# A change to a kernel

A Trainium2 kernel in raw Bass. Each change is traced through the code before it is run; then its result is given, and at the end why.

## The inputs

From the reference program:

~~~python
kernel_name = 'mk_adj_preln_d4_adj_r2_1ae990'
~~~

The reference program's inputs, by name, type and shape:

~~~text
x: float32 [1354, 256]
adj: int32 [1354, 1354]
L0_gnn_W: float32 [256, 256]
L1_gnn_W1: float32 [8, 256, 64]
L1_gnn_a1: float32 [8, 128]
L1_gnn_Wo: float32 [512, 256]
L1_gnn_ao: float32 [512]
L1_gnn_lin1_w: float32 [256, 512]
L1_gnn_lin1_b: float32 [512]
L1_gnn_lin2_w: float32 [512, 256]
L1_gnn_lin2_b: float32 [256]
L2_gnn_in_W: float32 [256, 256]
L2_gnn_in_b: float32 [256]
L2_gnn_out_W: float32 [256, 256]
L2_gnn_out_b: float32 [256]
L2_gnn_r_W: float32 [256, 768]
L2_gnn_r_b: float32 [256]
L2_gnn_z_W: float32 [256, 768]
L2_gnn_z_b: float32 [256]
L2_gnn_h_W: float32 [256, 768]
L2_gnn_h_b: float32 [256]
L2_gnn_o1_W: float32 [256, 256]
L2_gnn_o1_b: float32 [256]
L2_gnn_o2_W: float32 [256, 256]
L2_gnn_o2_b: float32 [256]
L3_gnn_W: float32 [256, 256]
L3_gnn_a: float32 [64]
L3_gnn_gamma: float32 [256]
L3_gnn_beta: float32 [256]
~~~

## The kernel

This version passes the check below. Parts that the changes do not touch are left out, as marked.

~~~python
import concourse.bass as bass
from concourse import mybir
from contextlib import ExitStack
F32 = mybir.dt.float32
F32R = mybir.dt.float32r
F16 = mybir.dt.float16
I32 = mybir.dt.int32
ALU = mybir.AluOpType
ACT = mybir.ActivationFunctionType
AX = mybir.AxisListType
RMAX = bass.bass_isa.ReduceOp.max
N, D = 1354, 256
NT = (N + 127) // 128
# ... lines 14 to 19 stand in the diff
        self.nc, self.ctx, self.tag, self.sems = nc, ctx, tag, []
    def sb(self, name, shape, dt):
        return self.ctx.enter_context(self.nc.sbuf_tensor(f"{self.tag}_{name}", shape, dt))
    def ps(self, name, shape, dt):
        return self.ctx.enter_context(self.nc.psum_tensor(f"{self.tag}_{name}", shape, dt))
    def sem(self, name):
        self.sems.append(self.nc.alloc_semaphore(f"{self.tag}_{name}"))
        return self.sems[-1]
    def block(self):
        self.ctx.callback(self.clear)
        return self.ctx.enter_context(self.nc.Block())
    def clear(self):
        self.nc.clear_and_free_semaphores(self.sems)
        self.nc.all_engine_barrier()
class Chain:
    def __init__(self, eng, sem):
        self.eng, self.sem, self.n = eng, sem, 0
    def done(self, ins):
        self.n += 1
        ins.then_inc(self.sem, 1)
    def wait(self):
        self.eng.wait_ge(self.sem, self.n)
    def step(self, ins):
        self.done(ins)
        self.wait()
def load_graph(nc, g, x_dram, adj_dram):
    with ExitStack() as ctx:
        s = Scope(nc, ctx, "load")
        NS = 3
        stage = s.sb("stage", [128, NS, N], I32)
        tp8 = [s.ps(f"tp8_{i}", [128, 8, 128], F16) for i in range(2)]
        tp3 = [s.ps(f"tp3_{i}", [128, NT - 8, 128], F16) for i in range(2)]
        arrived = [s.sem(f"arrived{i}") for i in range(NS)]
        x_in, cleared, ident_ok, even_ok, odd_ok, pad_ok = (
            s.sem(k) for k in ("x_in", "cleared", "ident_ok", "even_ok", "odd_ok", "pad_ok"))
        few = s.sb("few", [128, 3], F32)
        deg = [s.ps(f"deg{i}", [128, 512], F32) for i in range(3)]
        one16 = s.sb("one16", [128, 128], F16)
        turned, out8, out3, deg_mm, v = (s.sem(k) for k in ("turned", "out8", "out3", "deg_mm", "v"))
        block = s.block()
        def rows(t):
            return 128 if t < NT - 1 else TAIL
        @block.sync
        def _(sp):
            for t in range(NT):
                if t >= NS:
                    u = t - NS
                    sp.wait_ge(even_ok if u % 2 == 0 else odd_ok, u // 2 + 1)
                sp.dma_start(stage[0:rows(t), t % NS, :],
                             adj_dram[t * 128:t * 128 + rows(t), :]).then_inc(arrived[t % NS], 16)
        @block.gpsimd
        def _(pool):
            fills = [(g.A[:, :, N:NP], 0.0), (g.A[64:128, NT - 1, 0:N], 0.0), (g.x[64:128, NT - 1, :], 0.0),
                     (g.ident[:, :], 0.0), (g.ident16[:, :], 0.0), (g.ones[:, :], 1.0), (one16[:, :], 1.0)]
            for n, (region, value) in enumerate(fills):
                pool.memset(region, value).then_inc(cleared, 1)
                pool.wait_ge(cleared, n + 1)
            for m in (g.ident, g.ident16):
                pool.affine_select(out=m[:, :], in_=m[:, :], compare_op=ALU.not_equal, fill=1.0, base=0,
                                   pattern=[[-1, 128]], channel_multiplier=1).then_inc(ident_ok, 1)
            pool.wait_ge(ident_ok, 2)
            pool.tensor_copy(g.A[:, NT - 1, N:NP], g.ident16[:, TAIL:128]).then_inc(pad_ok, 1)
        def convert(eng, copy, t, ok):
            if t == NT - 1:
                eng.wait_ge(cleared, 7)
            eng.wait_ge(arrived[t % NS], 16 * (t // NS + 1))
            copy(g.A[0:rows(t), t, 0:N], stage[0:rows(t), t % NS, :]).then_inc(ok, 1)
        @block.scalar
        def _(act):
            act.dma_start(g.x[:, 0:NT - 1, :],
                          x_dram[0:(NT - 1) * 128, :].rearrange("(t p) f -> p t f", p=128)).then_inc(x_in, 16)
            act.wait_ge(cleared, 3)
            act.dma_start(g.x[0:TAIL, NT - 1, :], x_dram[(NT - 1) * 128:N, :]).then_inc(x_in, 16)
            for r in range(NT):
                if r % 2 == 1:
                    convert(act, lambda o, i: act.activation(o, i, ACT.Copy), r, odd_ok)
                if r >= 1:
                    act.wait_ge(turned, r)
                    act.activation(g.AT[:, 8:NT, (r - 1) * 128:r * 128], tp3[(r - 1) % 2][:, :, :],
                                   ACT.Copy).then_inc(out3, 1)
# ... lines 100 to 104 left out
        def _(dve):
# ... lines 106 to 114 left out
            for c, (a, w) in enumerate(CHV):
# ... lines 116 to 120 left out
        def _(pe):
# ... lines 122 to 135 left out
            for c, (a, w) in enumerate(CHV):
# ... lines 137 to 149 left out
def layernorm_relu(nc, g, tag, loads=()):
    with ExitStack() as ctx:
# ... lines 152 to 157 left out
        tp = [s.ps(f"tp{i}", [128, 2, 256], F32) for i in range(3)]
# ... lines 159 to 164 left out
        def _(dve):
# ... lines 166 to 177 left out
            for n, (a, k) in enumerate(pairs):
# ... lines 179 to 189 left out
        def _(pe):
            for n, (a, k) in enumerate(pairs):
# ... lines 192 to 199 left out
def cosine_attention(nc, g, wT):
    with ExitStack() as outer:
# ... lines 202 to 204 left out
        with ExitStack() as ctx:
# ... lines 206 to 209 left out
            bank = [s.ps(f"bank{i}", [128, 512], F32) for i in range(4)]
# ... lines 211 to 252 left out
def cosine_long(nc, g, wh, nsq):
    with ExitStack() as ctx:
# ... lines 255 to 258 left out
        diag = s.sb("diag", [128, NT, 128], F16)
        pt = [s.sb(f"pt{c}", [128, NT, CH[c][1]], F32) for c in range(3)]
        rsum = s.sb("rsum", [128, NT], F32)
        cosb = [s.ps(f"cosb{i}", [128, 512], F32) for i in range(4)]
        ag = [s.ps(f"ag{i}", [128, 512], F32) for i in range(4)]
# ... lines 264 to 274 left out
        def _(pe):
# ... lines 276 to 284 left out
            def cosines(c):
                a, w = CH[c]
                for t in range(NT):
# ... lines 288 to 290 left out
                    for q, (p, r) in enumerate(((0, 0), (0, 1), (1, 0))):
# ... lines 292 to 295 left out
            def add_up(c):
                for r in range(CH[c][0] // 128, (CH[c][0] + CH[c][1]) // 128):
                    if r >= 4:
                        pe.wait_ge(agg_out, r - 3)
                    off = r * 128 - CH[c][0]
                    for t in range(NT):
                        pe.wait_ge(pt_ok, NT * c + t + 1)
                        mm = pe.matmul(ag[r % 4][:, 0:D + 1], pt[c][:, t, off:off + 128], wh[:, t, :],
# ... lines 304 to 312 left out
        def _(act):
# ... lines 314 to 318 left out
            for c in range(3):
                w = CH[c][1]
# ... lines 321 to 325 left out
        def _(dve):
# ... lines 327 to 354 left out
            for c, (a, w) in enumerate(CH):
                for t in range(NT):
# ... lines 357 to 364 left out
                    for n, (lo, hi, m) in enumerate(pieces):
# ... lines 366 to 373 left out
def cosine_short(nc, g, wT, wh):
    with ExitStack() as ctx:
# ... lines 376 to 380 left out
        diag = s.sb("diag", [128, NT, 128], F16)
# ... lines 382 to 386 left out
        bank = [s.ps(f"bank{i}", [128, 512], F32) for i in range(8)]
# ... lines 388 to 397 left out
        def _(pe):
            for n, (m, c) in enumerate(blocks):
                a, w = CH[c]
# ... lines 401 to 416 left out
            for c, (a, w) in enumerate(CH):
# ... lines 418 to 423 left out
            for t in range(NT):
                for c, (a, w) in enumerate(CH):
# ... lines 426 to 442 left out
        def _(act):
            for n, (m, c) in enumerate(blocks):
                a, w = CH[c]
# ... lines 446 to 453 left out
            for c, (a, w) in enumerate(CH):
# ... lines 455 to 465 left out
        def _(dve):
# ... lines 467 to 482 left out
            for t in range(NT):
# ... lines 484 to 489 left out
                for c, (a, w) in enumerate(CH):
# ... lines 491 to 503 left out
def gat(nc, g, tag, inT, KT, space, H, O, val):
    w = space[:, 0:KT * H * O].rearrange("p (k o) -> p k o", o=H * O)
    ab = space[:, KT * H * O:(KT + 2) * H * O].rearrange("p (k o) -> p k o", o=H * O)
    with ExitStack() as ctx:
# ... lines 508 to 514 left out
        b.row = [s.sb(f"row{p}", [H, NP], F32R) for p in range(2)]
# ... lines 516 to 527 left out
def gat_prelude(nc, g, tag, inT, KT, w, ab, H, O, b):
    HO, V1 = H * O, O + 1
    val, wa = b.val, b.wa
    with ExitStack() as ctx:
# ... lines 532 to 546 left out
        sb_ = [s.ps(f"sb{i}", [128, 512], F32) for i in range(3)]
        ag = [s.ps(f"ag{i}", [128, 512], F32) for i in range(5)]
# ... lines 549 to 555 left out
        def _(pe):
# ... lines 557 to 566 left out
            for c, (a, wd) in enumerate(CH):
                for k in range(KT):
                    mm = pe.matmul(sb_[c][0:2 * H, 0:wd], wa[:, k, :], inT[:, k, a:a + wd],
# ... lines 570 to 584 left out
        def _(act):
# ... lines 586 to 599 left out
            for c, (a, wd) in enumerate(CH):
                ps = sb_[c][0:H, 0:wd]
                act.activation(ps, ps, ACT.Relu, bias=dcol[:, 0:1]).then_inc(relu_ok, 1)
                act.wait_ge(relu_ok, c + 1)
                act.activation(rowf[:, a:a + wd], ps, ACT.Exp, scale=-0.8).then_inc(exp_ok, 1)
            act.wait_ge(exp_ok, 3)
            act.activation(b.row[0][:, :], rowf[:, :], ACT.Copy).then_inc(hi_ok, 1)
# ... lines 607 to 610 left out
        def _(dve):
            c_ = Chain(dve, v)
            def peak(t):
                dve.wait_ge(val_ok, t + 1)
                for n, op in enumerate((ALU.max, ALU.min)):
                    dve.tensor_reduce(peaks[:, n, t:t + 1], vals[:, t, :, 0:O], axis=AX.XY, op=op).then_inc(peak_ok, 1)
            for n in range(2):
                for k in range(KT):
                    q = (n * KT + k) % 2
                    if n * KT + k >= 2:
                        dve.wait_ge(wa_ok, n * KT + k - 1)
                    c_.step(dve.tensor_tensor(prod[:, q, :], w[:, k, :], ab[:, n, :], ALU.mult))
                    dve.tensor_reduce(wa[:, k, n * H:(n + 1) * H], prod[:, q, :].rearrange("p (h o) -> p h o", h=H),
                                      axis=AX.X, op=ALU.add).then_inc(wa_ok, 1)
            if H > 1:
                vals = val[:, :, :].rearrange("p t (h o) -> p t h o", o=V1)
                c_.done(dve.memset(vals[:, :, :, O], 1.0))
                for t in range(early - 1):
                    peak(t)
            for c, (a, wd) in enumerate(CHV):
                dve.wait_ge(sd_mm, c + 1)
                ps = sb_[c][0:2 * H, 0:wd]
                c_.done(dve.tensor_reduce(tops[:, 0, c:c + 1], ps, axis=AX.X, op=ALU.max))
                c_.done(dve.tensor_reduce(tops[:, 1, c:c + 1], ps, axis=AX.X, op=ALU.min))
            c_.wait()
            c_.done(dve.tensor_reduce(top[:, 0:1], tops[:, 0, :], axis=AX.X, op=ALU.max))
            c_.step(dve.tensor_reduce(top[:, 1:2], tops[:, 1, :], axis=AX.X, op=ALU.min))
            c_.step(dve.tensor_tensor(top[:, 1:2], top[:, 0:1], top[:, 1:2], ALU.subtract))
            c_.step(dve.tensor_scalar(dtop[:, 0, :], g.ident[0:2 * H, 0:2 * H], top[:, 0:1], None, ALU.mult))
            dve.tensor_scalar(dtop[:, 1, :], g.ident[0:2 * H, 0:2 * H], top[:, 1:2], None,
                              ALU.mult).then_inc(top_ok, 1)
            dve.wait_ge(topb_mm, 1)
            dve.wait_ge(dn_mm, 1)
            c_.step(dve.tensor_copy(topb[:, :], ag[1][:, 0:4 * H]))
            c_.step(dve.tensor_copy(b.sd[:, :, :], ag[0][:, 0:NT * 2 * H].rearrange("p (t h) -> p t h", h=2 * H)))
            tb = topb[:, H:2 * H].unsqueeze(1).broadcast_to([128, NT, H])
            if H > 1:
                c_.step(dve.tensor_tensor(sn[:, :, :], b.sd[:, :, 0:H], tb, ALU.add))
                dve.tensor_scalar(sn[:, :, :], sn[:, :, :], 0.0, None, ALU.max).then_inc(dn_ok, 1)
            dve.tensor_tensor(dn[:, :, :], b.sd[:, :, H:2 * H], tb, ALU.subtract).then_inc(dn_ok, 1)
            c_.step(dve.tensor_tensor(dt[:, :], topb[0:H, H:2 * H], g.ident[0:H, 0:H], ALU.mult))
            dve.tensor_reduce(dcol[:, :], dt[:, :], axis=AX.X, op=ALU.add).then_inc(dcol_ok, 1)
            if H == 1:
                dve.wait_ge(f_ok, 2)
                for t in range(NT):
                    dve.wait_ge(wh_mm, t + 1)
                    c_.done(dve.tensor_copy(val[:, t, O:V1], b.f[:, t, 0, :]))
                    dve.tensor_tensor(val[:, t, 0:O], ag[2 + t % 3][:, 0:O], b.f[:, t, 0, :].broadcast_to([128, O]),
                                      ALU.mult).then_inc(val_ok, 1)
            else:
                for t in range(early - 1, NT):
                    peak(t)
                dve.wait_ge(peak_ok, 2 * NT)
                c_.done(dve.tensor_reduce(absmax[:, 0:1], peaks[:, 0, :], axis=AX.X, op=ALU.max))
                c_.step(dve.tensor_reduce(absmax[:, 1:2], peaks[:, 1, :], axis=AX.X, op=ALU.min))
                dve.scalar_tensor_tensor(out=absmax[:, 0:1], in0=absmax[:, 1:2], scalar=-1.0, in1=absmax[:, 0:1],
                                         op0=ALU.mult, op1=ALU.max).then_inc(max_ok, 1)
                dve.wait_ge(f_ok, 4)
                c_.step(dve.tensor_scalar(b.f[:, :, :, :], b.f[:, :, :, :], SCALE16, None, ALU.mult))
                dve.wait_ge(max_mm, 1)
                c_.step(dve.tensor_reduce(whmax[:, 0:1], ag[0][0:1, 0:128], axis=AX.X, op=ALU.max))
                c_.step(dve.tensor_scalar(whmax[:, 1:2], whmax[:, 0:1], WH_LOW, None, ALU.is_ge))
                c_.step(dve.tensor_scalar(whmax[:, 2:3], whmax[:, 0:1], WH_HIGH, None, ALU.is_le))
                c_.step(dve.tensor_tensor(whmax[:, 1:2], whmax[:, 1:2], whmax[:, 2:3], ALU.mult))
            c_.step(dve.tensor_reduce(ok[:, 0:1], topb[:, 3 * H:4 * H], axis=AX.X, op=ALU.max))
            c_.step(dve.tensor_scalar(ok[:, 0:1], ok[:, 0:1], SPREAD16 if H > 1 else SPREAD, None, ALU.is_le))
            c_.step(dve.tensor_scalar(ok[:, 1:2], g.fewest[:, 0:1], 0.5, None, ALU.is_gt))
            if H > 1:
                c_.step(dve.tensor_tensor(ok[0:1, 0:1], ok[0:1, 0:1], whmax[:, 1:2], ALU.mult))
            c_.step(dve.tensor_tensor(g.near[:, :], ok[0:1, 0:1], ok[0:1, 1:2], ALU.mult))
            dve.wait_ge(hi_ok, 1)
            c_.step(dve.tensor_tensor(b.row[1][:, :], rowf[:, :], b.row[0][:, :].bitcast(F32), ALU.subtract))
def hold(eng, sem, value, passed):
    eng.wait_ge(sem, value)
    eng.sem_inc(passed, 1)
def head_pairs(eng, H, body):
    with eng.Fori(0, H // 2 - 1) as pair:
        body(pair * 2, 0, 2)
        body(pair * 2 + 1, 1, 2)
    body(H - 2, 0, 1)
    body(H - 1, 1, 0)
# ... lines 692 to 701 stand in the diff
        sel = [s.sb(f"sel{e}", [H, 128], F32R) for e in range(2)]
# ... lines 703 to 711 stand in the diff
                               "agg_out", "sum_ok", "val_ok", "passed"))
        block = s.block()
        @block.sync
        def _(sp):
            sp.sem_inc(passed, 1)
# ... lines 717 to 733 stand in the diff
                        a, k = groups[n]
# ... lines 735 to 745 stand in the diff
                                               vv[e][:, t, 4:6, :], start=False, stop=t == NT - 1)
                        mm.then_inc(agg_mm, 1)
            head_pairs(pe, H, head)
        @block.gpsimd
        def _(pool):
            pool.sem_inc(agg_out, NG)
            pool.sem_inc(val_ok, 2)
            def select(h, e):
                src = g.ident[0:H, h:h + 1] if isinstance(h, int) else g.ident[0:H, bass.ds(h, 1)]
                pool.tensor_copy(sel[e][:, :], src.broadcast_to([H, 128])).then_inc(sel_ok, 1)
            def values(h, e):
                pool.tensor_tensor(vf[:, :, :, :],
                                   val[:, :, bass.ds(h * V1, V1)].unsqueeze(2).broadcast_to([128, NT, 2, V1]),
                                   b.f[:, :, :, bass.ds(h, 1)].broadcast_to([128, NT, 2, V1]),
                                   ALU.mult).then_inc(vf_ok, 1)
                pool.wait_ge(vhi_ok, h + 1)
                pool.tensor_tensor(vv[e][:, :, 1:6:4, :], vf[:, :, :, :], vv[e][:, :, 0:5:4, :],
                                   ALU.subtract).then_inc(vlo_ok, 1)
            def total(h, e):
                pool.wait_ge(val_ok, h + 2)
                pool.wait_ge(agg_out, NG * h + NG + NG)
                pool.tensor_tensor(both[:, :, :, :], parts[e][:, :, 0:4:2, :], parts[e][:, :, 1:4:2, :],
                                   ALU.add).then_inc(sum_ok, 1)
                hold(pool, sum_ok, 2 * h + 1, passed)
                pool.tensor_tensor(both[:, :, 0, :], both[:, :, 0, :],
                                   b.ri[:, :, bass.ds(h, 1)].broadcast_to([128, NT, V1]), ALU.mult).then_inc(sum_ok, 1)
                hold(pool, sum_ok, 2 * h + 2, passed)
                pool.tensor_tensor(val[:, :, bass.ds(h * V1, V1)], both[:, :, 0, :], both[:, :, 1, :],
                                   ALU.add).then_inc(val_ok, 1)
            select(0, 0)
            values(0, 0)
            select(1, 1)
            hold(pool, vlo_ok, 1, passed)
# ... lines 779 to 785 stand in the diff
                    hold(pool, vlo_ok, h + 2, passed)
                    hold(pool, val_ok, h + 3, passed)
                    values(h + 2, e)
            head_pairs(pool, H, head)
        @block.scalar
        def _(act):
            def high(h, e):
                act.wait_ge(vf_ok, h + 1)
                act.activation(vv[e][:, :, 0:5:4, :], vf[:, :, :, :], ACT.Copy).then_inc(vhi_ok, 1)
            def negate(h, e):
                act.wait_ge(vlo_ok, h + 1)
                act.activation(vv[e][:, :, 2:4, :], vv[e][:, :, 4:6, :], ACT.Copy, scale=-1.0).then_inc(vneg_ok, 1)
            high(0, 0)
# ... lines 799 to 825 stand in the diff
def gat_one_head(nc, g, tag, O, b):
    V1 = O + 1
    NB = 4
    with ExitStack() as ctx:
        s = Scope(nc, ctx, tag)
        sel = s.sb("sel", [1, 128], F32R)
        row = g.hT[:, :, :].rearrange("p f i -> p (f i)")[:, 0:3 * 512].rearrange("p (c i) -> p c i", i=512)
        pt = [s.sb(f"pt{c}", [128, NT, CH[c][1]], F32) for c in range(3)]
        sb_ = [s.ps(f"sb{i}", [128, 512], F32) for i in range(3)]
        ag = [s.ps(f"ag{i}", [128, 512], F32) for i in range(NB)]
        sel_ok, s_mm, row_ok, pt_ok, agg_mm, agg_out, sp_passed = (
            s.sem(k) for k in ("sel_ok", "s_mm", "row_ok", "pt_ok", "agg_mm", "agg_out", "sp_passed"))
        block = s.block()
        @block.sync
        def _(sp):
            sp.sem_inc(sp_passed, 1)
        @block.gpsimd
        def _(pool):
            pool.tensor_copy(sel[:, :], g.ones[0:1, :]).then_inc(sel_ok, 1)
        @block.tensor
        def _(pe):
            pe.wait_ge(sel_ok, 1)
            for c, (a, wd) in enumerate(CH):
                pe.matmul(sb_[c][:, 0:wd], sel[:, :], b.row[0][:, a:a + wd], start=True, stop=False)
                pe.matmul(sb_[c][:, 0:wd], sel[:, :], b.row[1][:, a:a + wd], start=False, stop=True).then_inc(s_mm, 1)
            for r in range(NT):
                c = r // 4
                if r >= NB:
                    pe.wait_ge(agg_out, r - NB + 1)
                for t in range(NT):
                    if r % 4 == 0:
                        pe.wait_ge(pt_ok, NT * c + t + 1)
                    mm = pe.matmul(ag[r % NB][:, 0:V1], pt[c][:, t, (r % 4) * 128:(r % 4 + 1) * 128], b.val[:, t, :],
                                   start=t == 0, stop=t == NT - 1)
                mm.then_inc(agg_mm, 1)
        @block.scalar
        def _(act):
            for c, (a, wd) in enumerate(CH):
                act.wait_ge(s_mm, c + 1)
                act.activation(row[:, c, 0:wd], sb_[c][:, 0:wd], ACT.Copy).then_inc(row_ok, 1)
            for r in range(NT):
                act.wait_ge(agg_mm, r + 1)
                act.activation(g.sums1[:, r, :], ag[r % NB][:, 0:V1], ACT.Copy).then_inc(agg_out, 1)
        @block.vector
        def _(dve):
            for c, (a, wd) in enumerate(CH):
                dve.wait_ge(row_ok, c + 1)
                for t in range(NT):
                    dve.scalar_tensor_tensor(out=pt[c][:, t, :], in0=row[:, c, 0:wd], scalar=b.hj[:, t, 0:1],
                                             in1=g.AT[:, t, a:a + wd], op0=ALU.max, op1=ALU.mult).then_inc(pt_ok, 1)
NEG = -9e15
def gat_rowwise(nc, g, tag, inT, KT, w, H, O, b):
    V1, HO = O + 1, H * O
    val = b.val
    with ExitStack() as ctx:
        s = Scope(nc, ctx, tag)
        wab = s.sb("wab", [128, KT, 128], F32)
        vh = s.sb("vh", [128, NT, V1], F32)
        drow = s.sb("drow", [128, NP], F32)
        e = s.sb("e", [128, NP], F32)
        bias = s.sb("bias", [128, NP], F32)
        p = s.sb("p", [128, NP], F32)
        pT = s.sb("pT", [128, NT, 128], F32)
        neg, total, inv = (s.sb(k, [128, 1], F32) for k in ("neg", "total", "inv"))
        bank = [s.ps(f"bank{i}", [128, 512], F32) for i in range(8)]
        wh_mm, val_ok, copied, d_mm, d_ok, v, sc_ok, p_ok, pn_ok, t_mm, t_ok, a_mm, a_ok, passed = (
            s.sem(k) for k in ("wh_mm", "val_ok", "copied", "d_mm", "d_ok", "v", "sc_ok", "p_ok", "pn_ok",
                               "t_mm", "t_ok", "a_mm", "a_ok", "passed"))
        block = s.block()
        @block.sync
        def _(sp):
            sp.sem_inc(passed, 1)
        @block.gpsimd
        def _(pool):
            pool.memset(p[:, N:NP], 0.0).then_inc(copied, 1)
            pool.wait_ge(copied, 1)
            pool.wait_ge(val_ok, NT)
            pool.sem_inc(a_ok, 1)
            with pool.Fori(0, H) as h:
                pool.wait_ge(a_ok, NT * h + 1)
                pool.sem_inc(passed, 1)
# ... lines 907 to 909 left out
        def _(pe):
# ... lines 911 to 917 left out
            with pe.Fori(0, H) as h:
                pe.wait_ge(copied, 2 * h + 3)
                for c, (a, wd) in enumerate(CH):
                    for k in range(KT):
                        mm = pe.matmul(bank[2 + c][:, 0:wd], wab[:, k, :], inT[:, k, a:a + wd],
# ... lines 923 to 935 left out
        def _(act):
            with act.Fori(0, H) as h:
                for r in range(NT):
                    act.wait_ge(sc_ok, NT * h + r + 1)
                    act.activation(p[:, 0:N], e[:, 0:N], ACT.Exp, bias=neg[:, 0:1],
                                   accum_out=total[:, 0:1]).then_inc(p_ok, 1)
                    act.wait_ge(a_mm, NT * h + r + 1)
                    act.sem_inc(passed, 1)
# ... lines 944 to 946 left out
        def _(dve):
# ... lines 948 to 956 left out
            with dve.Fori(0, H) as h:
                for c, (a, wd) in enumerate(CH):
                    dve.wait_ge(d_mm, 3 * h + c + 1)
                    dve.tensor_copy(drow[:, a:a + wd], bank[2 + c][:, 0:wd]).then_inc(d_ok, 1)
                dve.wait_ge(d_ok, 3 * h + 3)
                for r in range(NT):
# ... lines 963 to 972 left out
                    dve.tensor_reduce(neg[:, :], e[:, 0:N], axis=AX.X, op=ALU.max).then_inc(v, 1)
                    dve.wait_ge(v, base + 5)
                    dve.tensor_scalar(neg[:, :], neg[:, :], -1.0, None, ALU.mult).then_inc(sc_ok, 1)
# ... lines 976 to 984 left out
def normalise_elu(nc, g, tag, raw, H, O, outT, loads=()):
    HO, V1 = H * O, O + 1
    F = HO // 128
    with ExitStack() as ctx:
# ... lines 989 to 991 left out
        tp = [s.ps(f"tp{i}", [128, F, 128], F32) for i in range(3)]
        v, neg_ok, exp_ok, y_ok, turned, out = (s.sem(k) for k in ("v", "neg_ok", "exp_ok", "y_ok", "turned", "out"))
# ... lines 994 to 996 left out
        def _(dve):
# ... lines 998 to 1008 left out
            for t in range(NT):
# ... lines 1010 to 1014 left out
                dve.tensor_scalar(e[:, b, :], xn[:, b, :], 0.0, None, ALU.min).then_inc(neg_ok, 1)
# ... lines 1016 to 1019 left out
        def _(act):
            for t in range(NT + 1):
                if t < NT:
                    act.wait_ge(neg_ok, t + 1)
# ... lines 1024 to 1037 left out
def mlp(nc, g, tag, inT, weights, func, check_symmetry=False):
    w1, b1, w2, b2 = weights
    F = w2.shape[1]
    with ExitStack() as ctx:
        s = Scope(nc, ctx, tag)
        z = s.sb("z", [128, F, NP], F32)
        bank = [s.ps(f"bank{i}", [128, 512], F32) for i in range(8)]
# ... lines 1045 to 1047 left out
        if check_symmetry:
            diff = s.sb("diff", [128, NT, N], F16)
# ... lines 1050 to 1056 left out
        def _(pe):
            for n, (c, m) in enumerate(blocks):
                a, w = CH[c]
# ... lines 1060 to 1074 left out
        def _(act):
            for n, (c, m) in enumerate(blocks):
                a, w = CH[c]
# ... lines 1078 to 1097 left out
def gated_network(nc, g, d, tag, sides):
    with ExitStack() as ctx:
# ... lines 1100 to 1103 left out
        nm = [s.sb(f"nm{i}", [128, NT, D], F16) for i in range(2)]
        gate_weights(nc, g, d, tag, sides, gw, bw, deg, nm)
        gated_steps(nc, g, tag, sides, gw, bw, deg, nm)
def gate_weights(nc, g, d, tag, sides, gw, bw, deg, nm):
    with ExitStack() as ctx:
# ... lines 1109 to 1115 left out
        dlhs = s.sb("dlhs", [128, 2, 6], F16)
        dl1 = s.sb("dl1", [1, 6], F16)
        one16 = s.sb("one16", [1, 512], F16)
# ... lines 1119 to 1122 left out
        bank = [s.ps(f"bank{i}", [128, 512], F32) for i in range(8)]
# ... lines 1124 to 1127 left out
        HALF = 3 * D // 2
# ... lines 1129 to 1132 left out
        def _(sp):
            for i, name in enumerate(("in_W", "out_W")):
                sp.dma_start(win[:, i, :, :], d[name].rearrange("(k p) o -> p k o", p=128)).then_inc(w_in, 16)
            for i, name in enumerate(("r_WT", "z_WT", "h_WT")):
                sp.dma_start(wst[:, :, i * D:(i + 1) * D],
                             d[name].rearrange("(k p) o -> p k o", p=128)).then_inc(w_in, 16)
            for i, name in enumerate(("in_b", "out_b")):
                sp.dma_start(bcol[:, i, :], d[name]).then_inc(w_in, 16)
            for i, name in enumerate(("r_b", "z_b", "h_b")):
# ... lines 1142 to 1162 left out
        def _(pe):
            pe.wait_ge(lhs_ok, 13)
            for c, (a, w) in enumerate(CHV):
# ... lines 1166 to 1189 left out
            for n, (side, k, half) in enumerate(prods):
# ... lines 1191 to 1193 left out
                for i, (sd, o) in enumerate(terms):
# ... lines 1195 to 1199 left out
        def _(act):
# ... lines 1201 to 1206 left out
            for n, (side, k, half) in enumerate(prods):
# ... lines 1208 to 1211 left out
        def _(dve):
# ... lines 1213 to 1215 left out
            for q, (a, w) in enumerate(CHV):
# ... lines 1217 to 1226 left out
            for half in range(2):
                cols = slice(half * HALF, (half + 1) * HALF)
                ps = bank[4 + half][0:6, 0:HALF]
                dve.wait_ge(b_mm, half + 1)
                c.step(dve.tensor_copy(bhi[:, cols], ps))
                c.step(dve.tensor_tensor(blo[:, cols], ps, bhi[:, cols].bitcast(F32), ALU.subtract))
# ... lines 1233 to 1235 left out
            for n, (side, k, half) in enumerate(prods):
# ... lines 1237 to 1240 left out
def gated_steps(nc, g, tag, sides, gw, bw, deg, nm):
# ... lines 1242 to 1245 left out
    with ExitStack() as ctx:
# ... lines 1247 to 1252 left out
        sums = [s.ps(f"sums{i}", [128, 512], F32) for i in range(2)]
        gate = [s.ps(f"gate{i}", [128, 512], F32) for i in range(6)]
# ... lines 1255 to 1263 left out
        number = {u: n for n, u in enumerate(uses)}
# ... lines 1265 to 1278 left out
        def _(pe):
# ... lines 1280 to 1309 left out
            def gates(step, c, turn_last_chunk):
                a, w = CHV[c]
                G = 3 * step + c
# ... lines 1313 to 1317 left out
                pe.wait_ge(st_lo, G + 1)
                for m in range(6):
                    pe.wait_ge(gate_out, 6 * G + m + 1)
# ... lines 1321 to 1327 left out
                pe.wait_ge(rs_lo, G + 1)
# ... lines 1329 to 1361 left out
        def _(act):
# ... lines 1363 to 1372 left out
            def state_high(step, c):
                a, w = CHV[c]
                G = 3 * step + c
                act.wait_ge(rz_mm, 4 * G + 4)
                act.activation(st[0][:, :, 0:w], g.hT[:, :, a:a + w], ACT.Copy).then_inc(st_hi, 1)
            def gates(step, c, turn_last_chunk):
                w = CHV[c][1]
                G = 3 * step + c
                for m in range(4):
                    act.wait_ge(rz_mm, 4 * G + m + 5)
                    if m == 2:
                        act.wait_ge(upd, 3 * G + 1)
                    act.activation((r, z)[m // 2][:, m % 2, 0:w], gate[m][:, 0:w], ACT.Sigmoid).then_inc(gate_out, 1)
                    if m == 1:
                        act.wait_ge(rs_ok, G + 1)
# ... lines 1388 to 1392 left out
                for m in range(2):
                    act.wait_ge(h_mm, 2 * G + m + 3)
# ... lines 1395 to 1422 left out
        def _(dve):
# ... lines 1424 to 1437 left out
            def reset(step, c):
                a, w = CHV[c]
                G = 3 * step + c
                dve.wait_ge(gate_out, 6 * G + 2 + 6)
                dve.tensor_tensor(rsf[:, :, 0:w], r[:, :, 0:w], g.hT[:, :, a:a + w], ALU.mult).then_inc(rs_ok, 1)
                dve.wait_ge(rs_hi, G + 1)
                dve.tensor_tensor(rs[1][:, :, 0:w], rsf[:, :, 0:w], rs[0][:, :, 0:w].bitcast(F32),
                                  ALU.subtract).then_inc(rs_lo, 1)
            def update(step, c):
                a, w = CHV[c]
                G = 3 * step + c
                dve.wait_ge(gate_out, 6 * G + 6 + 6)
                old = g.hT[:, :, a:a + w]
                dve.tensor_tensor(ht[:, :, 0:w], ht[:, :, 0:w], old, ALU.subtract).then_inc(upd, 1)
                dve.wait_ge(upd, 3 * G + 2)
                dve.tensor_tensor(ht[:, :, 0:w], ht[:, :, 0:w], z[:, :, 0:w], ALU.mult).then_inc(upd, 1)
                dve.wait_ge(upd, 3 * G + 3)
                dve.tensor_tensor(old, old, ht[:, :, 0:w], ALU.add).then_inc(new_ok, 1)
                dve.wait_ge(new_ok, G + 1)
# ... lines 1457 to 1491 left out
def batchnorm_out(nc, g, raw, H, O, gamma_dram, beta_dram, out_dram):
    V1 = O + 1
    with ExitStack() as ctx:
# ... lines 1495 to 1501 left out
        bank = [s.ps(f"bank{i}", [128, 512], F32) for i in range(2)]
# ... lines 1503 to 1516 left out
        def _(pe):
            for b, (src, ok) in enumerate(((hp, hp_ok), (sq, sq_ok))):
# ... lines 1519 to 1557 left out
def program(nc, d, out):
    with ExitStack() as ctx:
        s = Scope(nc, ctx, "g")
        g = Graph()
        g.A = s.sb("A", [128, NT, NP], F16)
        g.AT = s.sb("AT", [128, NT, NP], F16)
# ... lines 1564 to 1566 left out
        g.ident16 = s.sb("ident16", [128, 128], F16)
# ... lines 1568 to 1571 left out
        def attention_weights(scope, name, KT, H, O, w_dram, ai_dram, aj_dram):
# ... lines 1573 to 1575 left out
            for n, a in enumerate((ai_dram, aj_dram)):
# ... lines 1577 to 1652 left out
~~~

## The check

Each version is built for the chip and then run in the instruction-level simulator with its race detector on. The run must end, and the outputs must be finite and agree with the reference within bounds. A version can fail by a data race, a semaphore race, a deadlock, NaN or inf, wrong values, a read of memory that it has not written, or a refusal by the build. The simulator fills memory that was never written with NaN and refuses most reads of bytes that still belong to an earlier tile. The race detector takes semaphore waits and drains, with what follows from them, as order. Queue order serves between TensorE's matmuls and transposes, except in the row-tile case below; on another engine it does not order a compute instruction's write after an earlier compute instruction's read, whatever the distance. It also counts as data races, when nothing orders them, two engines on one PSUM bank and 32-partition quadrant, reads included; two matmuls from different row tiles of one tiling mode into one bank and quadrant; and two Pool instructions in which different Q7 cores both read or both write the same 16 partitions, the cores being counted from each operand's start partition. A wait on an engine's compute instruction covers its earlier compute instructions. Most reads of SBUF or PSUM bytes last written under another tensor's name are refused, padding included.

## Change 1, to the kernel above

~~~diff
--- before.py
+++ after.py
@@ -14,6 +14,7 @@
 NP = NT * 128
 TAIL = N - (NT - 1) * 128
 CH = [(0, 512), (512, 512), (1024, NP - 1024)]
+HALVES = [(0, (NT + 1) // 2 * 128), ((NT + 1) // 2 * 128, NT // 2 * 128)]
 CHV = [(0, 512), (512, 512), (1024, N - 1024)]
 class Scope:
     def __init__(self, nc, ctx, tag):
@@ -692,10 +693,10 @@
 def gat_heads(nc, g, tag, H, O, b, space):
     V1 = O + 1
     G = 2 if 8 * V1 <= 512 else 1
-    groups = [(a, k) for c in CH for a in range(c[0] // 128, (c[0] + c[1]) // 128, G)
+    groups = [(a, k) for c in HALVES for a in range(c[0] // 128, (c[0] + c[1]) // 128, G)
               for k in (min(G, (c[0] + c[1]) // 128 - a),)]
     NG, NB = len(groups), 4
-    in_chunk = [[n for n, (a, k) in enumerate(groups) if c[0] <= a * 128 < c[0] + c[1]] for c in CH]
+    in_chunk = [[n for n, (a, k) in enumerate(groups) if c[0] <= a * 128 < c[0] + c[1]] for c in HALVES]
     val, hj = b.val, b.hj
     with ExitStack() as ctx:
         s = Scope(nc, ctx, tag)
@@ -703,9 +704,9 @@
         vf = g.hT[:, :, :].rearrange("p f i -> p (f i)")[:, 0:NT * 2 * V1].rearrange("p (t q o) -> p t q o", q=2, o=V1)
         both = space[:, 0:NT * 2 * V1].rearrange("p (t q o) -> p t q o", q=2, o=V1)
         vv = [s.sb(f"vv{e}", [128, NT, 6, V1], F16) for e in range(2)]
-        neg = [s.sb(f"neg{c}", [128, NT, CH[c][1]], F16) for c in range(3)]
+        neg = [s.sb(f"neg{c}", [128, NT, HALVES[c][1]], F16) for c in range(2)]
         parts = [s.sb(f"parts{e}", [128, NT, 4, V1], F32) for e in range(2)]
-        row = [s.ps(f"row{i}", [128, 512], F32) for i in range(3)]
+        row = [s.ps(f"row{i}", [128, 2, 512], F32) for i in range(2)]
         ag = [s.ps(f"ag{i}", [128, 512], F32) for i in range(NB)]
         sel_ok, vf_ok, vhi_ok, vlo_ok, vneg_ok, row_mm, neg_ok, agg_mm, agg_out, sum_ok, val_ok, passed = (
             s.sem(k) for k in ("sel_ok", "vf_ok", "vhi_ok", "vlo_ok", "vneg_ok", "row_mm", "neg_ok", "agg_mm",
@@ -717,17 +718,20 @@
         @block.tensor
         def _(pe):
             def rows(h, e, c):
-                a, wd = CH[c]
+                a, wd = HALVES[c]
                 pe.wait_ge(sel_ok, h + 1)
                 if not (isinstance(h, int) and h == 0):
-                    pe.wait_ge(neg_ok, 3 * NT * (h - 1) + NT * (c + 1))
-                pe.matmul(row[c][:, 0:wd], sel[e][:, :], b.row[0][:, a:a + wd], start=True, stop=False)
-                pe.matmul(row[c][:, 0:wd], sel[e][:, :], b.row[1][:, a:a + wd], start=False, stop=True).then_inc(row_mm, 1)
-            for c in range(3):
+                    pe.wait_ge(neg_ok, 2 * NT * (h - 1) + NT * (c + 1))
+                for q, n in enumerate((512, wd - 512)):
+                    for p in range(2):
+                        mm = pe.matmul(row[c][:, q, 0:n], sel[e][:, :], b.row[p][:, a + q * 512:a + q * 512 + n],
+                                       start=p == 0, stop=p == 1)
+                mm.then_inc(row_mm, 1)
+            for c in range(2):
                 rows(0, 0, c)
             def head(h, e, follow):
                 pe.wait_ge(vneg_ok, h + 1)
-                for c in range(3):
+                for c in range(2):
                     if follow:
                         rows(h + 1, 1 - e, c)
                     for n in in_chunk[c]:
@@ -735,11 +739,11 @@
                         last = n - NB if n >= NB else max(m for m in range(NG) if m % NB == n % NB) - NG
                         pe.wait_ge(agg_out, NG * h + last + 1 + NG)
                         for i in range(k):
-                            off = (a + i) * 128 - CH[c][0]
+                            off = (a + i) * 128 - HALVES[c][0]
                             out = ag[n % NB][:, i * 4 * V1:(i + 1) * 4 * V1]
                             for t in range(NT):
                                 if n == in_chunk[c][0] and i == 0:
-                                    pe.wait_ge(neg_ok, 3 * NT * h + NT * c + t + 1)
+                                    pe.wait_ge(neg_ok, 2 * NT * h + NT * c + t + 1)
                                 pe.matmul(out, neg[c][:, t, off:off + 128], vv[e][:, t, 0:4, :],
                                           start=t == 0, stop=False)
                                 mm = pe.matmul(out[:, 2 * V1:4 * V1], g.AT[:, t, (a + i) * 128:(a + i + 1) * 128],
@@ -779,7 +783,7 @@
             values(1, 1)
             def head(h, e, follow):
                 if follow == 2:
-                    hold(pool, row_mm, 3 * (h + 1), passed)
+                    hold(pool, row_mm, 2 * (h + 1), passed)
                     select(h + 2, e)
                 total(h, e)
                 if follow == 2:
@@ -799,27 +803,27 @@
             negate(0, 0)
             def head(h, e, follow):
                 act.wait_ge(val_ok, h + 1)
-                for c in range(3):
+                for c in range(2):
                     for n in in_chunk[c]:
                         a, k = groups[n]
                         act.wait_ge(agg_mm, NG * h + n + 1)
                         act.activation(parts[e][:, a:a + k, :, :],
                                        ag[n % NB][:, 0:k * 4 * V1].rearrange("p (i q o) -> p i q o", q=4, o=V1),
                                        ACT.Copy).then_inc(agg_out, 1)
+                        if follow and n == in_chunk[1][1]:
+                            negate(h + 1, 1 - e)
                     if follow and c == 0:
                         high(h + 1, 1 - e)
-                    if follow and c == 1:
-                        negate(h + 1, 1 - e)
             head_pairs(act, H, head)
         @block.vector
         def _(dve):
             def head(h, e, follow):
-                for c in range(3):
-                    a, wd = CH[c]
-                    dve.wait_ge(row_mm, 3 * h + c + 1)
+                for c in range(2):
+                    a, wd = HALVES[c]
+                    dve.wait_ge(row_mm, 2 * h + c + 1)
                     dve.wait_ge(agg_out, NG * h + in_chunk[c][-1] + 1)
                     for t in range(NT):
-                        dve.scalar_tensor_tensor(out=neg[c][:, t, :], in0=row[c][:, 0:wd],
+                        dve.scalar_tensor_tensor(out=neg[c][:, t, :], in0=row[c][:, :, :].rearrange("p q i -> p (q i)")[:, 0:wd],
                                                  scalar=hj[:, t, bass.ds(h, 1)], in1=g.AT[:, t, a:a + wd],
                                                  op0=ALU.is_ge, op1=ALU.mult).then_inc(neg_ok, 1)
             head_pairs(dve, H, head)
~~~

### Trace

1. The diff, in order.
 - `HALVES`: NT = 1481 // 128 = 11, NP = 1408, so it is [(0, 768), (768, 640)].
 - `groups` and `in_chunk` in `gat_heads` are built over `HALVES` instead of `CH`.
 - `neg` becomes two SBUF tensors, and `row` becomes two PSUM tensors [128, 2, 512] F32.
 - `rows` issues four matmuls per half, one `row_mm` increment after them, and a `neg_ok` wait with 2·NT.
 - PE `head` has two chunks, `off` from `HALVES`, and a 2·NT `neg_ok` wait.
 - The Pool hold on `row_mm` becomes 2·(h+1).
 - ACT has two chunks, and `negate` moves inside the group loop at `n == in_chunk[1][1]`.
 - DVE has two chunks and reads a flattened `row[c]`.

2. Groups. For G = 2, half 0 (tiles 0–5) gives (0,2), (2,2), (4,2), and half 1 (tiles 6–10) gives (6,2), (8,2), (10,1). NG is 6 and `in_chunk` is [[0,1,2],[3,4,5]]. The old chunks also gave six groups. For G = 1, NG is 11 and `in_chunk` is [0..5], [6..10]. All eleven tiles are covered once, and `in_chunk[1][1]` exists in both cases (4 or 7).

3. Space. `neg` takes 11·768·2 = 16896 plus 11·640·2 = 14080 bytes per partition. That is 30976 in all, as 11·1408·2 was before, so SBUF does not grow. `row` takes 2 × 4 KiB = 4 banks and `ag` 4 more, which is exactly 8. Does something outside hold a bank? `gat_prelude` opens 3 + 5 banks and `gat_rowwise` opens 8, each as a stage with its own scope, so the surrounding printed structure leaves all eight free.

4. Row matmuls. For c = 0, `enumerate((512, wd - 512))` gives n = 512 and 256; for c = 1, 512 and 128. The outputs are `row[c][:, 0, 0:512]` and `row[c][:, 1, 0:n]`. Each q is one 2 KiB bank, so no matmul spans two. The moving slices for c = 1 are 768:1280 and 1280:1408, ending at NP, the width of `b.row`. Within each q, p = 0 has `start` and p = 1 has `stop`. Could the `start` of q = 1 clear q = 0's written bits? By the Trainium skill's PSUM page, a first matmul clears only its own bank, so it cannot.

5. One increment for four matmuls. `mm` is the q = 1, p = 1 matmul. The TensorE page says matmuls start and complete in program order, so a `row_mm` wait covers all four. DVE reads `rearrange("p q i -> p (q i)")[:, 0:wd]`: columns 0–511 are q = 0, and 512–767 (or 512–639) are the written part of q = 1. No unwritten column is read. The read spans two banks, and the engine-details page allows one instruction to read several PSUM banks. The instruction has one tensor input in PSUM and one in SBUF, which is legal on DVE. `neg[c][:, t, :]` and the `g.AT` slice have the same width wd.

6. Is `row[c]` overwritten while DVE reads it? Rows of head h+1 wait for `neg_ok` at 2·11·h + 11·(c+1). For h = 0 these are 11 and 22, and for h = 3 they are 77 and 88. DVE posts 11 per half and 22 per head, so these values mean half c of head h is finished. The other half lies in other banks, so PE writing `row[0]` beside DVE reading `row[1]` meets no shared bank.

7. Is `neg[c]` overwritten while PE reads it? DVE waits for `agg_out` at NG·h + `in_chunk[c][-1]` + 1. Pool seeds NG, so with G = 2 and h = 1 the values 9 and 12 mean 3 and 6 evacuations of head 0. Those are exactly the groups that read that half. For h = 0, values 3 and 6 are met by the seed. PE reads behind `neg_ok` at 22h + 11c + t + 1, taken at the first group of the half; later groups follow in PE order after all eleven waits. `off` for tile 10 is 1280 − 768 = 512, ending at 640, in bounds.

8. `sel`. `select(h + 2, e)` waits for `row_mm` at 2(h+1). Preamble rows give 2 and each following head gives 2 more, so that value means head h's rows are finished, the last readers of `sel[e]`. The last select is at h = H−3.

9. `ag` reuse. With NG = 6, n = 0 yields last = 4 − 6 = −2, a wait of 6h + 5, which is the evacuation of group 4 of the previous head in the same bank. For n = 4, last = 0 gives 6h + 7, group 0 of this head. Both match.

10. Moved `negate(h + 1, 1 - e)`. It runs after group 4 (or 7), with `high(h + 1, 1 - e)` already issued after c = 0. It waits for `vlo_ok` at h + 2. Could that close a cycle? The increment comes from Pool's `values(h + 1)`, issued in the preamble for h = 0, otherwise at the end of Pool head h−1. It needs `vhi_ok` h + 2, which `high` posts earlier on ACT, and `total(h-1)`, which needs evacuations only through head h−1. Nothing there needs head h's remaining groups, so no cycle forms. It runs once per head with `follow`, since 4 or 7 occurs only in c = 1, so `vneg_ok` still reaches h + 2 for the next head.

11. Memory order of that negate. It writes `vv[1-e][:, :, 2:4, :]`, last read by PE in head h−1. ACT has by then waited for `agg_mm` past NG·h, covering all of head h−1. The sources at index 4 and 5 are covered by the `vhi_ok` → Pool → `vlo_ok` chain. `high`, at an agg_mm wait of NG·h + 3 or 6, overwrites indices 0 and 4 under the same cover.

12. Does PE stall for ever at rows(h+1)? For c = 0 it needs DVE half 0 of head h, which needs rows of h (issued in head h−1) and evacuations of head h−1. For c = 1, DVE needs all head h−1 evacuations, and ACT issues those after a negate(h) whose inputs close by step 10. `sel_ok` at h + 2 needs `row_mm` at 2h, which is rows of head h−1. At the last head `follow` is 0 and only the `neg_ok` waits remain, met by 22·H increments.

13. Leftovers. The diff's hunks converted every `CH` and factor 3 that they show in `gat_heads`; the arithmetic per element and the accumulation order over t are unaltered.

14. Forecast: the change holds. The riskiest new access is the two-bank DVE read of `row[c]` against PE's next rows, closed by `pe.wait_ge(neg_ok, 2 * NT * (h - 1) + NT * (c + 1))`. The moved negate is closed by `high` standing earlier on ACT. What doubt remains lies in the exactly full PSUM and in builder rules not covered by the Trainium skill.

Verdict before the run: it passes the check (chance of passing: 90 in 100).

### Result

The version passed the check.

## Why change 1 passed

A near version deadlocked:

~~~text
DeadlockException: Deadlock detected!
simulate(): machine quiescent with 7 timeline(s) still parked — deadlock:
  The program has branches, so an instruction said to be still to come may never run.
  Core 0: PE is stuck at I-3063 (RegisterAlu, just before kernel.py:727): gat8h_vneg_ok (Sem104) is 1 and must be >= 2. Everything found on this core that adds to it has run; ACT I-4145 (Activation, kernel.py:801) is the last in program order.
[cut]
~~~

From that version to this one:

~~~diff
--- before.py
+++ after.py
@@ -811,8 +811,8 @@
                                        ag[n % NB][:, 0:k * 4 * V1].rearrange("p (i q o) -> p i q o", q=4, o=V1),
                                        ACT.Copy).then_inc(agg_out, 1)
+                        if follow and n == in_chunk[1][1]:
+                            negate(h + 1, 1 - e)
                     if follow and c == 0:
                         high(h + 1, 1 - e)
-                        if n == in_chunk[1][1] and follow:
-                            negate(h + 1, 1 - e)
             head_pairs(act, H, head)
         @block.vector
~~~

The easiest thing to break was the moved `negate`. PE opens each head with `pe.wait_ge(vneg_ok, h + 1)`, so ACT must negate once per following head. The trip test `if follow and n == in_chunk[1][1]` stands inside the group loop. With G = 2 it fires at n = 4, with G = 1 at n = 7, both in the second half, after `high(h + 1, 1 - e)` has run at the end of the first half.

The near version put that test under `follow and c == 0`, after the loop. There n is left at 2 (or 5), never 4 (or 7), so only `negate(0, 0)` runs. The message fits: `gat8h_vneg_ok` is 1, must reach 2, and every increment found has run; PE is parked at head 1. That rule comes from the code and the message.

Inside the loop the wait also closes without a cycle. `negate(h + 1)` needs `vlo_ok` at h + 2, from `values(h + 1)`, which needs `high(h + 1)` and evacuations only through head h−1.

The two-bank `row[c]` is protected by `pe.wait_ge(neg_ok, 2 * NT * (h - 1) + NT * (c + 1))`. The pass shows this in the simulator; no chip run is shown.

The trace in hindsight. The forecast was right. Step 10 decided it: 4 or 7 occurs only in the second half, so the negate runs once per following head, after ACT has issued the `high(h + 1)` that Pool's `values(h + 1)` waits for before it posts `vlo_ok`.

Step 12 is false twice. "only the `neg_ok` waits remain": PE's last head still waits on `vneg_ok` at H and on `agg_out`. "ACT issues those after a negate(h)": within head h−1 that negate follows group 4, so with G = 2 only group 5 comes after it; groups 0–4 come before. Neither alters the result. Step 7 is loose for half 1: its six evacuations are those of the groups of both halves, not exactly of the groups that read that half; the wait still covers the readers.

Step 3 took all eight banks to be free while lines of `gat` are left out; the pass settles that the build finds room, and also the builder doubt in step 14.

To carry over. When a semaphore-posting call is moved within a chunked loop and guarded by a loop index, run the index by hand at its new place and check that the guard fires once per following head, after the calls on its own engine that its inputs need, and that the wait which needs it is then met.
